# A change to a kernel

A Trainium2 kernel in raw Bass. Each change is traced through the code before it is run; then its result is given, and at the end why.

## The inputs

From the reference program:

~~~python
kernel_name = 'mk_perceiver_d4_seqx_r4_58e76d'
~~~

The reference program's inputs, by name, type and shape:

~~~text
x: float32 [8, 64, 256]
ctx_1024: float32 [8, 1601, 256]
mask_BxS2_bf1: bool [8, 1601]
mask_1x1xSxS2_fk1: float32 [1, 1, 64, 1601]
mask_BxSxS2_ff0: float32 [8, 64, 1601]
L0_xattn_ln_x_g: float32 [256]
L0_xattn_ln_x_b: float32 [256]
L0_xattn_ln_l_g: float32 [256]
L0_xattn_ln_l_b: float32 [256]
L0_xattn_qn_g: float32 [64]
L0_xattn_kn_g: float32 [64]
L0_xattn_Wq: float32 [256, 1024]
L0_xattn_Wkv: float32 [256, 2048]
L0_xattn_Wout: float32 [1024, 256]
L0_xattn_bout: float32 [256]
L0_attn_Wq: float32 [256, 256]
L0_attn_bq: float32 [256]
L0_attn_Wk: float32 [256, 256]
L0_attn_bk: float32 [256]
L0_attn_Wv: float32 [256, 256]
L0_attn_bv: float32 [256]
L0_attn_Wo: float32 [256, 256]
L0_attn_bo: float32 [256]
L0_ffn_Wr: float32 [256, 8]
L0_ffn_br: float32 [8]
L0_ffn_W1: float32 [8, 256, 256]
L0_ffn_b1: float32 [8, 256]
L0_ffn_W2: float32 [8, 256, 256]
L0_ffn_b2: float32 [8, 256]
L1_xattn_wq: float32 [256, 256]
L1_xattn_bq: float32 [256]
L1_xattn_wk: float32 [256, 256]
L1_xattn_bk: float32 [256]
L1_xattn_wv: float32 [256, 256]
L1_xattn_bv: float32 [256]
L1_xattn_wo: float32 [256, 256]
L1_xattn_bo: float32 [256]
L1_attn_ln_g: float32 [256]
L1_attn_ln_b: float32 [256]
L1_attn_f_in_w: float32 [1024, 256]
L1_attn_f_conv_w: float32 [512, 4]
L1_attn_f_conv_b: float32 [512]
L1_attn_f_xproj_w: float32 [96, 512]
L1_attn_f_dt_w: float32 [512, 64]
L1_attn_f_dt_b: float32 [512]
L1_attn_f_Alog: float32 [512, 16]
L1_attn_f_D: float32 [512]
L1_attn_f_out_w: float32 [256, 512]
L1_attn_b_in_w: float32 [1024, 256]
L1_attn_b_conv_w: float32 [512, 4]
L1_attn_b_conv_b: float32 [512]
L1_attn_b_xproj_w: float32 [96, 512]
L1_attn_b_dt_w: float32 [512, 64]
L1_attn_b_dt_b: float32 [512]
L1_attn_b_Alog: float32 [512, 16]
L1_attn_b_D: float32 [512]
L1_attn_b_out_w: float32 [256, 512]
L1_ffn_gate_w: float32 [8, 256]
L1_ffn_gate_b: float32 [8]
L1_ffn_w1: float32 [8, 256, 1024]
L1_ffn_b1: float32 [8, 1024]
L1_ffn_w3: float32 [8, 256, 1024]
L1_ffn_b3: float32 [8, 1024]
L1_ffn_w2: float32 [8, 512, 256]
L1_ffn_b2: float32 [8, 256]
L1_ffn_sw1: float32 [256, 1024]
L1_ffn_sb1: float32 [1024]
L1_ffn_sw3: float32 [256, 1024]
L1_ffn_sb3: float32 [1024]
L1_ffn_sw2: float32 [512, 256]
L1_ffn_sb2: float32 [256]
L2_xattn_Wq: float32 [256, 256]
L2_xattn_Wk: float32 [256, 256]
L2_xattn_Wv: float32 [256, 256]
L2_attn_in_proj_w: float32 [512, 256]
L2_attn_conv_w: float32 [256, 4]
L2_attn_conv_b: float32 [256]
L2_attn_x_proj_w: float32 [33, 256]
L2_attn_A_log: float32 [256, 16]
L2_attn_D_param: float32 [256]
L2_attn_out_proj_w: float32 [256, 256]
L2_ffn_Wr: float32 [256, 8]
L2_ffn_br: float32 [8]
L2_ffn_W1: float32 [8, 256, 1024]
L2_ffn_b1: float32 [8, 1024]
L2_ffn_W2: float32 [8, 1024, 256]
L2_ffn_b2: float32 [8, 256]
L3_xattn_Wq: float32 [256, 256]
L3_xattn_bq: float32 [256]
L3_xattn_Wk: float32 [256, 256]
L3_xattn_bk: float32 [256]
L3_xattn_Wv: float32 [256, 256]
L3_xattn_bv: float32 [256]
L3_xattn_Wp: float32 [256, 256]
L3_xattn_bp: float32 [256]
L3_attn_Wq: float32 [256, 256]
L3_attn_Wk: float32 [256, 64]
L3_attn_Wv: float32 [256, 64]
L3_attn_Wo: float32 [256, 256]
L3_ffn_W_qkv: float32 [256, 768]
L3_ffn_b_qkv: float32 [768]
L3_ffn_W_gate: float32 [256, 8]
L3_ffn_b_gate: float32 [8]
L3_ffn_W_experts: float32 [8, 256, 256]
L3_ffn_b_experts: float32 [8, 256]
~~~

## The kernel

This version passes the check below. Parts that the changes do not touch are left out, as marked.

~~~python
from contextlib import ExitStack, contextmanager
import numpy as np
import concourse.bass as bass
from concourse import mybir
P = 128
B, S, D = 8, 64, 256
N = B * S
NT = N // P
KT = D // P
CTX = 1601
CT = -(-CTX // P)
CLAST = CTX - (CT - 1) * P
# ... lines 13 to 33 left out
        self.eng, self.sem, self.n, self.i = eng, sem, 0, None
# ... lines 35 to 53 left out
def take_wait(L, n=0):
    L.nc.vector.memset(L.unused[:, n:n + 1], 0.0)
class Layer:
    def __init__(self, nc, ctx, aps):
        self.nc, self.aps = nc, aps
        def sb(name, shape, dt=F32):
            return ctx.enter_context(nc.sbuf_tensor(name, shape, dt))
        self.x = sb("x_tok", [P, NT, D])
        self.z = sb("z_tok", [P, NT, D])
        self.zT = sb("z_feat", [P, KT, N])
# ... lines 64 to 69 left out
        self.weights = [sb("weights_a", [P, WCOLS[0]]), sb("weights_b", [P, WCOLS[1]])]
# ... lines 71 to 77 left out
        def sem(n):
            return ctx.enter_context(nc.semaphore(n))
        self.routed_layers = 0
        self.ctx_ahead_loaded = sem("ctx_ahead_loaded")
# ... lines 82 to 87 stand in the diff
C_IDENT, C_FLIP, C_FOLD, C_HEADS, C_PAIR, C_HALF, C_CAUSAL, C_IOTA = 0, 128, 256, 320, 328, 360, 362, 426
C_NONHEAD, C_BLK64, C_BLK16 = 434, 434, 562
C_ALIBI = 690
C_PARITY = 690 + 16 * S
# ... lines 92 to 131 left out
def norm_vector(L, dve, chain, ln_stats_ready, rstd_ready, z_ready, z=None):
# ... lines 133 to 141 left out
    for h in range(2):
# ... lines 143 to 146 left out
        last.then_inc(z_ready, 1)
def norm_scalar(L, act, ln_stats_ready, rstd_ready, twice=False):
    nc = L.nc
    for h in range(2):
        rstd = L.rstd[:, 2 * h:2 * h + 2]
        act.wait_ge(ln_stats_ready, h + 1)
        nc.scalar.activation(rstd, L.mv[:, 2 * h:2 * h + 2, 1], ACT.Ln, scale=1.0 + EPS if twice else 1.0,
                             bias=L.eps[:, 1:2] if twice else L.eps[:, 0:1]).then_inc(rstd_ready, 1)
        act.wait_ge(rstd_ready, 2 * h + 1)
        nc.scalar.activation(rstd, rstd, ACT.Exp, scale=-0.5).then_inc(rstd_ready, 1)
def keep_busy(L, bank, n, cols=512):
    for _ in range(n):
        L.nc.tensor.matmul(bank[:, 0:cols], L.ident, L.const[:, 0:cols], start=True, stop=True)
def turn_tensor(L, pe, wide, zT_turned, z_ready, z=None):
    nc = L.nc
    z = z or L.z
    for h in range(2):
        pe.wait_ge(z_ready, h + 1)
        for k in range(KT):
            for t in (2 * h, 2 * h + 1):
                c = k * 2 * P + (t % 2) * P
                last = nc.tensor.transpose(wide[:, h, c:c + P], z[:, t, k * P:(k + 1) * P], L.ident)
        last.then_inc(zT_turned, 1)
def turned_half(wide, h):
    return wide[:, h, :].rearrange("p (k n) -> p k n", k=KT)
def self_attention(L, nc, name, w, off, scale, bias_cols, mask, turn_out, w_ready):
    with ExitStack() as ctx:
        def sb(n, shape, dt=F32):
            return ctx.enter_context(nc.sbuf_tensor(name + n, shape, dt))
        def sem(n):
            s = ctx.enter_context(nc.semaphore(name + n))
            sems.append(s)
            return s
        sems = []
        ps = ctx.enter_context(nc.psum_tensor(name + "banks", [P, 8, 512], F32))
        wq, wk, wv, wo = (w[:, o:o + KT * D].rearrange("p (k n) -> p k n", k=KT) for o in off)
        bq, bk, bv, bo = bias_cols or (None, None, None, None)
        qd = sb("q_of_head", [P, KT, B, 2, S])
        kT = sb("kT", [P, KT, N])
# ... lines 186 to 197 left out
        z_ready = sem("z_ready")
        hs_ready = sem("head_scale_ready")
        zT_turned = sem("zT_turned")
        zT_ready = sem("zT_ready")
# ... lines 202 to 226 left out
        with nc.Block() as block:
# ... lines 228 to 231 left out
            def _(dve):
# ... lines 233 to 241 left out
                dve.wait_ge(zT_turned, 2)
                nc.vector.tensor_copy(L.zT[:, :, N // 2:N], turned_half(ps, 1)).then_inc(zT_ready, 1)
# ... lines 244 to 258 left out
                else:
                    nc.vector.tensor_copy(kT[:, 1, :], ps[:, 7, :]).then_inc(qk_dve, 1)
# ... lines 261 to 310 left out
            def _(act):
                norm_scalar(L, act, ln_stats_ready, rstd_ready)
                act.wait_ge(zT_turned, 1)
                nc.scalar.activation(L.zT[:, :, 0:N // 2], turned_half(ps, 0), ACT.Copy).then_inc(zT_ready, 1)
# ... lines 315 to 327 left out
                if bk is not None:
                    nc.scalar.activation(kT[:, 0, :], ps[:, 5, :], ACT.Identity,
                                         bias=w[:, bk:bk + 1]).then_inc(qk_act, 1)
                else:
                    nc.scalar.activation(kT[:, 0, :], ps[:, 5, :], ACT.Copy).then_inc(qk_act, 1)
# ... lines 333 to 362 left out
            def _(pe):
# ... lines 364 to 367 left out
                pe.wait_ge(zT_ready, 2)
# ... lines 369 to 442 left out
def attention_and_experts(L, nc, w, w_ready, at):
    name, scale = "L3_ffn_", HD ** -0.5
    with ExitStack() as ctx:
        def sb(n, shape, dt=F32):
            return ctx.enter_context(nc.sbuf_tensor(name + n, shape, dt))
        def sem(n):
            s = ctx.enter_context(nc.semaphore(name + n))
            sems.append(s)
            return s
        sems = []
        ps = ctx.enter_context(nc.psum_tensor(name + "banks", [P, 8, 512], F32))
        wq, wk, wv = (w[:, at[n]:at[n] + KT * D].rearrange("p (k n) -> p k n", k=KT) for n in ("Wq", "Wk", "Wv"))
        wr = w[:, at["Wr"]:at["Wr"] + KT * E].rearrange("p (k n) -> p k n", k=KT)
        bq, bk, bv = (at[n] for n in ("bq", "bk", "bv"))
# ... lines 457 to 467 left out
        kT = sb("kT", [P, KT, N])
# ... lines 469 to 480 left out
        z_ready = sem("z_ready")
        hs_ready = sem("head_scale_ready")
        zT_turned = sem("zT_turned")
        zT_ready = sem("zT_ready")
# ... lines 485 to 522 left out
        with nc.Block() as block:
# ... lines 524 to 530 left out
            def _(dve):
# ... lines 532 to 539 left out
                dve.wait_ge(zT_turned, 2)
                nc.vector.tensor_copy(L.zT[:, :, N // 2:N], turned_half(ps, 1)).then_inc(zT_ready, 1)
# ... lines 542 to 553 left out
                nc.vector.tensor_scalar(kT[:, 1, :], ps[:, 7, :], w[:, bk + 1:bk + 2], None, ALU.add).then_inc(qk_dve, 1)
# ... lines 555 to 614 left out
            def _(act):
                norm_scalar(L, act, ln_stats_ready, rstd_ready)
                act.wait_ge(zT_turned, 1)
                nc.scalar.activation(L.zT[:, :, 0:N // 2], turned_half(ps, 0), ACT.Copy).then_inc(zT_ready, 1)
# ... lines 619 to 629 left out
                nc.scalar.activation(kT[:, 0, :], ps[:, 5, :], ACT.Identity, bias=w[:, bk:bk + 1]).then_inc(qk_act, 1)
# ... lines 631 to 674 left out
            def _(pe):
# ... lines 676 to 679 left out
                pe.wait_ge(zT_ready, 2)
# ... lines 681 to 697 left out
                def scores(half_n, k):
                    for t in (2 * half_n, 2 * half_n + 1):
                        for b in range(2):
                            tok = t * P + b * S
                            for j in range(4):
                                c = (t % 2) * 256 + (k * 2 + b) * S
                                last = nc.tensor.matmul(ps[:, j, c:c + S],
                                                        qd[32 * j:32 * j + 32, k, 2 * t + b, :, :].rearrange("p h s -> p (h s)"),
                                                        kT[32 * j:32 * j + 32, k, tok:tok + S], start=True, stop=True)
                    return last
                def expert(e):
# ... lines 709 to 711 left out
                    for t in range(NT):
                        for k in range(KT):
                            last = nc.tensor.matmul(y_view(e)[:, t, :], L.zT[:, k, t * P:(t + 1) * P],
# ... lines 715 to 781 left out
def load_l2_ahead(L, sp, part):
    if part < 2:
        sp.dma_start(L.ctx_ahead[part], L.aps["ctx_feat"][part].rearrange("(k p) n -> p k n", p=P)
                     ).then_inc(L.ctx_ahead_loaded, 16)
# ... lines 786 to 791 stand in the diff
CHUNKS = [(c, min(512, CTX - c)) for c in range(0, CTX, 512)]
def load_ctx_tok(sp, dst, src, sem):
    full = (CT - 1) * P
    sp.dma_start(dst[:, 0:CT - 1, :], src[0:full, :].rearrange("(t p) d -> p t d", p=P)).then_inc(sem, 16)
    sp.dma_start(dst[0:CLAST, CT - 1, :], src[full:CTX, :]).then_inc(sem, 16)
def tile_rows(t):
    return CLAST if t == CT - 1 else P
def l2_xattn(L, nc, w, w_ready, at):
    name = "L2_xattn_"
    PAIRS = B // 2
    RING = 4
    FEAT = 4
    HALVES = [(0, 7), (7, CT)]
    GROUPS = [(0, 4), (4, 4), (8, 4), (12, 1)]
    with ExitStack() as ctx:
        sems = []
        def sb(n, shape, dt=F32):
            return ctx.enter_context(nc.sbuf_tensor(name + n, shape, dt))
        def sem(n):
            s = ctx.enter_context(nc.semaphore(name + n))
            sems.append(s)
            return s
        ps = ctx.enter_context(nc.psum_tensor(name + "banks", [P, 8, 512], F32))
        wq, wk, wv = (w[:, at[n]:at[n] + KT * D].rearrange("p (k n) -> p k n", k=KT) for n in ("Wq", "Wk", "Wv"))
        qT = L.z[:, :, :].rearrange("p t d -> p (t d)").rearrange("p (k n) -> p k n", k=KT)
        oT = L.zT
        q2T = sb("q_by_Wk", [P, KT, N])
        cT = L.ctx_ahead + [sb("ctx_feat_%d" % n, [P, KT, CTX]) for n in range(2, FEAT)]
        ck = [sb("ctx_tok_%d" % n, [P, CT, D]) for n in range(RING)]
        mk = [L.mask_ahead, sb("mask_1", [P, CTX])]
        sc = sb("scores", [P, CTX])
        mx = sb("max", [P, len(CHUNKS)])
# ... lines 824 to 831 left out
        z_ready = sem("z_ready")
        zT_turned = sem("zT_turned")
        zT_ready = sem("zT_ready")
        q_projected = sem("q_projected")
# ... lines 836 to 838 left out
        mask_loaded = [sem("mask_loaded_%d" % n) for n in range(2)]
# ... lines 840 to 850 left out
        with nc.Block() as block:
            @block.sync
            def _(sp):
                def load_feat(b):
                    if b >= FEAT:
                        sp.wait_ge(scored, (b - FEAT) // 2 + 1)
                    sp.dma_start(cT[b % FEAT][:, :, :], L.aps["ctx_feat"][b].rearrange("(k p) n -> p k n", p=P)
                                 ).then_inc(cT_loaded[b % FEAT], 16)
                def load_tok(u):
                    for h, (a, c) in enumerate(HALVES):
                        for j in range(2):
# ... lines 862 to 864 left out
                            sp.dma_start(ck[b % RING][:, a:c, :], L.aps["ctx_tok_by_row"][b, :, a:c, :]
                                         ).then_inc(ck_loaded[b % RING][h], 16)
                def load_mask(u):
                    if u >= 2:
                        sp.wait_ge(s_taken, u - 1)
                    for j in range(2):
                        sp.dma_start(mk[u % 2][j * S:(j + 1) * S, :], L.aps["mask_BSS2"][2 * u + j]
                                     ).then_inc(mask_loaded[u % 2], 16)
# ... lines 873 to 880 left out
            def _(dve):
                chain = Chain(dve, dve_chain)
                norm_vector(L, dve, chain, ln_stats_ready, rstd_ready, z_ready)
                dve.wait_ge(zT_turned, 2)
                nc.vector.tensor_copy(L.zT[:, :, N // 2:N], turned_half(ps, 1)).then_inc(zT_ready, 1)
                def scores_taken(u):
                    if u == 0:
                        dve.wait_ge(L.ctx_ahead_loaded, 64)
                    else:
                        dve.wait_ge(mask_loaded[u % 2], 32 * ((u - 1) // 2) + 32)
# ... lines 891 to 921 left out
            def _(act):
                nc.scalar.preload_act_table_set("natural_log_exp_and_others")
                norm_scalar(L, act, ln_stats_ready, rstd_ready)
                act.wait_ge(zT_turned, 1)
                nc.scalar.activation(L.zT[:, :, 0:N // 2], turned_half(ps, 0), ACT.Copy).then_inc(zT_ready, 1)
                for m in range(KT):
                    act.wait_ge(q_projected, m + 1)
                    nc.scalar.activation(qT[:, m, :], ps[:, 2 + m, :], ACT.Copy).then_inc(q_ready, 1)
                for m in range(KT):
                    act.wait_ge(q_projected, KT + m + 1)
# ... lines 932 to 950 left out
            def _(pe):
# ... lines 952 to 955 left out
                pe.wait_ge(zT_ready, 2)
                for n, (wt, src, bank) in enumerate(((wq, L.zT, 2), (wk, qT, 0))):
                    pe.wait_ge(q_ready, 2 * n)
                    for m in range(KT):
# ... lines 960 to 962 left out
                        last.then_inc(q_projected, 1)
# ... lines 964 to 1034 left out
def l0_xattn(L, nc, w, w_ready, at):
    name = "L0_xattn_"
    INNER, DH = 1024, 64
# ... lines 1038 to 1056 left out
    with ExitStack() as ctx:
        sems = []
        def sb(n, shape, dt=F32):
            return ctx.enter_context(nc.sbuf_tensor(name + n, shape, dt))
        def sem(n):
            s = ctx.enter_context(nc.semaphore(name + n))
            sems.append(s)
            return s
        wide, bS, bO, bT = psum4(nc, ctx, name)
        wq, wk, wv = (w[:, at[n]:at[n] + KT * INNER].rearrange("p (k n) -> p k n", k=KT) for n in ("Wq", "Wk", "Wv"))
# ... lines 1067 to 1100 left out
        z_ready = sem("z_ready")
        zT_turned = sem("zT_turned")
        zT_ready = sem("zT_ready")
# ... lines 1104 to 1106 left out
        q_projected = sem("q_projected")
# ... lines 1108 to 1112 left out
        ctx_loaded = [sem("ctx_loaded_%d" % n) for n in range(2)]
        mask_loaded = sem("mask_loaded")
# ... lines 1115 to 1167 left out
        with nc.Block() as block:
            @block.sync
            def _(sp):
                near = (TILES - 1) * P
                def load_ctx(b):
# ... lines 1173 to 1178 left out
                    sp.dma_start(xn[b % 2][:, 0:TILES - 1, 0:D], far).then_inc(ctx_loaded[b % 2], 16)
                    sp.dma_start(xn[b % 2][0:NEAR, TILES - 1, 0:D], rows[near:CTX, :]).then_inc(ctx_loaded[b % 2], 16)
                def load_feat(b):
# ... lines 1182 to 1185 left out
                    sp.dma_start(xnT[b % 2][:, :, SCORES:CTX + 1], feat[:, :, FIRST:CTX]).then_inc(feat_loaded[b % 2], 16)
# ... lines 1187 to 1200 left out
                def load_mask(b):
                    if b >= 1:
                        sp.wait_ge(mask_ready, 2 * b)
                    for c, n in enumerate((FIRST, CTX - FIRST)):
                        row = L.aps["mask_BS2"][b:b + 1, c * FIRST:c * FIRST + n]
                        sp.dma_start(mrow8[c * S:(c + 1) * S, 0:n], row.broadcast_to([S, n])).then_inc(mask_loaded, 16)
# ... lines 1207 to 1244 left out
            def _(dve):
                chain = Chain(dve, dve_chain)
                def ctx_stats(b, tiles):
                    if tiles[0] == 0:
                        dve.wait_ge(ctx_loaded[b % 2], 32 * (b // 2) + 32)
# ... lines 1250 to 1281 left out
                dve.wait_ge(zT_turned, 2)
                for k in range(KT):
                    nc.vector.tensor_scalar(L.zT[:, k, N // 2:N], turned_half(wide, 1)[:, k, :],
                                            w[:, at["ln_l_gc"] + k:at["ln_l_gc"] + k + 1],
                                            w[:, at["ln_l_bc"] + k:at["ln_l_bc"] + k + 1], ALU.mult, ALU.add
                                            ).then_inc(zT_ready, 1)
# ... lines 1288 to 1443 left out
            def _(pool):
# ... lines 1445 to 1453 left out
                def mask_row(b):
                    if b:
                        pool.wait_ge(xn_ready, 3 * b + 3)
                    pool.wait_ge(mask_loaded, 32 * b + 32)
# ... lines 1458 to 1493 left out
            def _(act):
# ... lines 1495 to 1497 left out
                act.wait_ge(zT_turned, 1)
                for k in range(KT):
                    nc.scalar.activation(L.zT[:, k, 0:N // 2], turned_half(wide, 0)[:, k, :], ACT.Identity,
                                         scale=w[:, at["ln_l_gc"] + k:at["ln_l_gc"] + k + 1],
                                         bias=w[:, at["ln_l_bc"] + k:at["ln_l_bc"] + k + 1]).then_inc(zT_ready, 1)
# ... lines 1503 to 1514 left out
                def keys_turned(k, x):
# ... lines 1516 to 1518 left out
                    nc.scalar.activation(xnT[0][:, k, a:a + n * P], bT[:, 0, 0:n * P], ACT.Identity,
                                         scale=w[:, at["ln_x_gc"] + k:at["ln_x_gc"] + k + 1],
                                         bias=w[:, at["ln_x_bc"] + k:at["ln_x_bc"] + k + 1]).then_inc(xT_act, 1)
                for p in range(NQ):
                    act.wait_ge(q_projected, p + 1)
# ... lines 1524 to 1534 left out
                nc.scalar.activation(xnT[0][:, :, CTX + 1:KC], L.zT[:, :, 0:S - 1], ACT.Copy).then_inc(xT_act, 1)
# ... lines 1536 to 1606 left out
            def _(pe):
                pe.wait_ge(L.const_loaded, 16)
                turn_tensor(L, pe, wide, zT_turned, z_ready)
                pe.wait_ge(zT_ready, 4)
                pe.wait_ge(L.wq_loaded, 16)
                def project_q(p):
# ... lines 1613 to 1617 left out
                    last.then_inc(q_projected, 1)
# ... lines 1619 to 1734 left out
                def apply_v(s):
                    p = s % NQ
                    pe.wait_ge(ohT_ready, s + 1)
                    for k in range(KT):
                        for j in range(4):
                            c = 2 * p * DH + 32 * j
                            h = j // 2
                            last = nc.tensor.matmul(bO[32 * j:32 * (j + 1), 256:256 + S], wv[:, k, c:c + 32],
# ... lines 1743 to 1747 left out
                for s in range(STEPS + 2):
                    b, p = divmod(s, NQ)
# ... lines 1750 to 1786 left out
def l1_xattn(L, nc, w, w_ready, at):
    name = "L1_xattn_"
    QUADS = B * KT
    KU, VU = KT * len(CHUNKS), -(-CT // 2)
    UNITS = KU + VU
    SPARE_BANKS = (4, 6, 7)
    RING = 5
    TILE_ORDER = [CT - 1, *range(CT - 1)]
# ... lines 1795 to 1800 stand in the diff
            return ctx.enter_context(nc.sbuf_tensor(name + n, shape, dt))
        def sem(n):
            s = ctx.enter_context(nc.semaphore(name + n))
            sems.append(s)
            return s
# ... lines 1806 to 1812 stand in the diff
        qd = sb("q_of_head", [P, KT, B, 2, S])
        hs = sb("head_scale", [P, 2])
        hb = sb("head_bias", [P, KT, 2])
        sc = sb("scores", [P, 4, CTX])
        mx = sb("max", [P, 4, len(CHUNKS)])
# ... lines 1818 to 1830 left out
        z_ready = sem("z_ready")
        zT_turned = sem("zT_turned")
        zT_ready = sem("zT_ready")
        hs_ready = sem("head_scale_ready")
        q_projected = sem("q_projected")
        q_act = sem("q_act_ready")
        q_dve = sem("q_dve_ready")
        mask_loaded = sem("mask_loaded")
        ctx_loaded = [sem("ctx_loaded_%d" % n) for n in range(2)]
        unit_projected = sem("unit_projected")
        unit_ready = sem("unit_ready")
# ... lines 1842 to 1846 left out
        turned = sem("probs_turned")
        pT_ready = sem("probsT_ready")
        weighed = sem("weighed")
        att_ready = sem("att_ready")
# ... lines 1851 to 1856 stand in the diff
                return range(b * UNITS + KU, (b + 1) * UNITS)
            return range((b + 1) * UNITS, (b + 1) * UNITS + KU) if b + 1 < B else range(0)
        uses = [("unit", i) for i in range(KU)]
        for s in range(QUADS + 1):
            if s >= 1:
                uses += [("turn", CT * (s - 1) + n) for n in range(CT)]
            if s < QUADS:
                uses += [("unit", i) for i in units_of(s)]
        bank_of = {use: SPARE_BANKS[n % 3] for n, use in enumerate(uses)}
        bank_user_before = {use: uses[n - 3] for n, use in enumerate(uses) if n >= 3}
        def unit(i):
            b, u = divmod(i, UNITS)
            return b, u, bank_of["unit", i]
# ... lines 1870 to 1883 stand in the diff
                chain = Chain(dve, dve_chain)
                norm_vector(L, dve, chain, ln_stats_ready, rstd_ready, z_ready)
                dve.wait_ge(w_ready[0], w_ready[1])
                chain(nc.vector.tensor_scalar(hs[:, :], L.parity, HD ** -0.5, None, ALU.mult))
# ... lines 1888 to 1890 left out
                dve.wait_ge(zT_turned, 2)
                nc.vector.tensor_copy(L.zT[:, :, N // 2:N], turned_half(ps, 1)).then_inc(zT_ready, 1)
                dve.wait_ge(mask_loaded, 32)
                chain(nc.vector.tensor_scalar(mk[:, :], mk[:, :], -1e9, None, ALU.mult))
                dve.wait_ge(q_projected, 2)
# ... lines 1896 to 1898 left out
                def unit_taken(i):
                    b, u, bank = unit(i)
                    dve.wait_ge(unit_projected, i + 1)
                    if u < KU:
                        m, c = divmod(u, len(CHUNKS))
                        a, n = CHUNKS[c]
                        nc.vector.tensor_scalar(kT[:, m, a:a + n], ps[:, bank, 0:n], w[:, at["bk"] + m:at["bk"] + m + 1],
                                                None, ALU.add).then_inc(unit_ready, 1)
                    else:
                        v = u - KU
                        n = min(2, CT - 2 * v)
                        r = tile_rows(2 * v)
                        nc.vector.tensor_copy(V[0:r, 2 * v:2 * v + n, :],
                                              ps[0:r, bank, 0:n * D].rearrange("p (a n) -> p a n", n=D)).then_inc(unit_ready, 1)
                def scores_taken(s):
                    for i, c in enumerate(CHUNK_ORDER):
                        a, n = CHUNKS[c]
                        dve.wait_ge(scored, 4 * s + i + 1)
                        take_wait(L)
                        for j in range(4):
                            nc.vector.tensor_tensor_reduce(sc[:, j, a:a + n], ps[:, j, 0:n], mk[:, a:a + n], 1.0, -3.0e38,
# ... lines 1920 to 1930 left out
                def attended(s):
                    b, g = divmod(s, KT)
                    dve.wait_ge(weighed, CT * (s + 1))
                    chain(nc.vector.tensor_copy(rs_of[:, :], ps[:, 5, P:2 * P]))
                    chain(nc.vector.tensor_tensor(out[:, :, :].rearrange("p h s -> p (h s)"), ps[:, 5, 0:P], rs_of[:, :],
                                                  ALU.mult))
                    chain(nc.vector.tensor_scalar(even[:, :], out[:, 0, :], L.parity[:, 0:1],
                                                  w[:, at["bv"] + g:at["bv"] + g + 1], ALU.mult, ALU.add))
# ... lines 1939 to 1950 stand in the diff
                    if s >= 1:
# ... lines 1952 to 1957 stand in the diff
                                inverse_sums(s)
                        if not units:
                            inverse_sums(s)
                for half in range(2):
                    dve.wait_ge(projected, half + 1)
                    nc.vector.tensor_tensor(L.x[:, 2 * half:2 * half + 2, :], L.x[:, 2 * half:2 * half + 2, :],
                                            ps[:, half, :].rearrange("p (b n) -> p b n", n=D), ALU.add)
            @block.scalar
# ... lines 1966 to 1978 stand in the diff
                        r = tile_rows(t)
                        act.wait_ge(turned, i + 1)
                        if i >= RING:
                            act.wait_ge(weighed, i - RING + 1)
                        nc.scalar.activation(pT[0:r, i % RING, :, :],
                                             ps[0:r, bank_of["turn", i], :].rearrange("p (a n) -> p a n", n=P), ACT.Copy).then_inc(pT_ready, 1)
                def exponentials(s):
# ... lines 1986 to 1988 left out
                    for j in range(4):
                        nc.scalar.activation(sc[:, j, :], sc[:, j, :], ACT.Exp, bias=nm[:, j:j + 1],
                                             accum_out=sm[:, j:j + 1]).then_inc(exp_ready, 1)
                for s in range(QUADS + 1):
                    if s >= 1:
                        weights_turned(s - 1)
                    if s < QUADS:
# ... lines 1996 to 2011 stand in the diff
                        if kind == "unit":
                            pe.wait_ge(unit_ready, i + 1)
                        else:
# ... lines 2015 to 2037 stand in the diff
                    if i == 0:
                        pe.wait_ge(unit_ready, b * UNITS + 4 * (g + 1))
                    pe.wait_ge(s_taken, 4 * (4 * s + i))
                    for j in range(4):
                        last = nc.tensor.matmul(ps[:, j, 0:n],
                                                qd[32 * j:32 * j + 32, g, b, :, :].rearrange("p h s -> p (h s)"),
                                                kT[32 * j:32 * j + 32, g, a:a + n], start=True, stop=True)
                    last.then_inc(scored, 1)
                def turn_weights(s, n):
# ... lines 2047 to 2052 left out
                    for j in range(4):
                        last = nc.tensor.transpose(ps[0:r, bank_of["turn", i], j * P:(j + 1) * P], sc[:, j, t * P:t * P + r], L.ident)
# ... lines 2055 to 2062 left out
                def weigh(s, n):
                    b, g = divmod(s, KT)
# ... lines 2065 to 2067 left out
                    if n == 0:
                        spread_inverse_sums(s)
                        pe.wait_ge(unit_ready, (b + 1) * UNITS)
                    pe.wait_ge(pT_ready, i + 1)
                    for j in range(4):
                        c = P * g + 32 * j
# ... lines 2074 to 2080 stand in the diff
                for s in range(QUADS + 1):
                    n = done = 0
                    for i, c in enumerate(CHUNK_ORDER):
                        while s >= 1 and n < TURNED_BEFORE[i]:
# ... lines 2085 to 2091 left out
                    if s < QUADS:
                        for i in units_of(s):
                            project_unit(i)
# ... lines 2095 to 2103 left out
def l3_xattn(L, nc, w, w_ready, at):
# ... lines 2105 to 2108 left out
    ALL = B * NG
    LAG = 3
    with ExitStack() as ctx:
        sems = []
        def sb(n, shape, dt=F32):
            return ctx.enter_context(nc.sbuf_tensor(name + n, shape, dt))
        def sem(n):
            s = ctx.enter_context(nc.semaphore(name + n))
            sems.append(s)
            return s
        ps = ctx.enter_context(nc.psum_tensor(name + "banks", [P, 8, 512], F32))
        wq, wk, wv, wp = (w[:, at[n]:at[n] + KT * D].rearrange("p (k n) -> p k n", k=KT)
                          for n in ("Wq", "Wk", "Wv", "Wp"))
        bq = w[:, at["bq"]:at["bq"] + D]
        bk = w[:, at["bk"]:at["bk"] + D]
        blk = L.const[:, C_BLK16:C_BLK16 + P]
        cT = sb("ctx_feat", [P, 2, KT, CTX])
# ... lines 2126 to 2141 left out
        z_ready = sem("z_ready")
        zT_turned = sem("zT_turned")
        zT_ready = sem("zT_ready")
        q_projected = sem("q_projected")
# ... lines 2146 to 2182 left out
        with nc.Block() as block:
# ... lines 2184 to 2199 left out
            def _(dve):
# ... lines 2201 to 2203 left out
                dve.wait_ge(zT_turned, 2)
                nc.vector.tensor_copy(L.zT[:, :, N // 2:N], turned_half(ps, 1)).then_inc(zT_ready, 1)
                dve.wait_ge(w_ready[0], w_ready[1])
                dve.wait_ge(q_projected, 1)
# ... lines 2208 to 2296 left out
            def _(act):
                nc.scalar.preload_act_table_set("natural_log_exp_and_others")
                norm_scalar(L, act, ln_stats_ready, rstd_ready)
                act.wait_ge(zT_turned, 1)
                nc.scalar.activation(L.zT[:, :, 0:N // 2], turned_half(ps, 0), ACT.Copy).then_inc(zT_ready, 1)
# ... lines 2302 to 2319 left out
            def _(pe):
# ... lines 2321 to 2324 left out
                pe.wait_ge(zT_ready, 2)
# ... lines 2326 to 2330 left out
                last.then_inc(q_projected, 1)
# ... lines 2332 to 2404 left out
                pe.wait_ge(oT_ready, B)
# ... lines 2406 to 2415 left out
def mamba(L, nc, name, w, at, w_ready, DI, R, b_row, turns, twice):
# ... lines 2417 to 2432 left out
    with ExitStack() as ctx:
        sems = []
        def sb(n, shape, dt=F32):
            return ctx.enter_context(nc.sbuf_tensor(name + n, shape, dt))
        def sem(n):
            s = ctx.enter_context(nc.semaphore(name + n))
            sems.append(s)
            return s
# ... lines 2441 to 2462 left out
        z_ready = sem("z_ready")
        first_rstd_ready = sem("first_rstd_ready")
        zT_turned = sem("zT_turned")
        zT_ready = sem("zT_ready")
# ... lines 2467 to 2500 left out
        with nc.Block() as block:
# ... lines 2502 to 2517 left out
            def _(dve):
# ... lines 2519 to 2521 left out
                for part in range(2):
                    dve.wait_ge(zT_turned, part + 1)
# ... lines 2524 to 2531 left out
                    last.then_inc(zT_ready, 1)
                if twice:
                    for k in range(KT):
                        g, b = at["ln_g"] + k, at["ln_b"] + k
                        turned = banks[:, 0:2, k * 2 * P:(k + 1) * 2 * P].rearrange("p h (b s) -> p h b s", s=S)
                        nc.vector.tensor_scalar(zT2[:, k, :].rearrange("p (h b s) -> p h b s", h=2, s=S),
                                                turned[:, :, :, ::-1],
                                                w[:, g:g + 1], w[:, b:b + 1], ALU.mult, ALU.add
                                                ).then_inc(zT_ready, 1)
# ... lines 2541 to 2619 left out
            def _(act):
# ... lines 2621 to 2632 left out
                for d, pre in enumerate(turns):
# ... lines 2634 to 2648 left out
                    for q in range(PC):
# ... lines 2650 to 2657 left out
                        nc.scalar.activation(part, part, ACT.Ln, bias=1.0).then_inc(dt_logs_ready, 1)
# ... lines 2659 to 2714 left out
            def _(pe):
# ... lines 2716 to 2767 left out
                pe.wait_ge(zT_ready, KT)
                for m in range(MT):
                    project(0, m, 0)
                if ND > 1:
                    pe.wait_ge(zT_ready, 2 * KT)
# ... lines 2773 to 2863 left out
    ps = logit_ps.rearrange("p (t e) -> p t e", e=E)
# ... lines 2865 to 2881 left out
        last = nc.vector.max(mx8[:, t, :], sel[:, t, :])
    chain(last)
    for t in range(NT):
        last = nc.vector.max_index(ix8[:, t, :], mx8[:, t, :], sel[:, t, :])
# ... lines 2886 to 2900 left out
def route_vector(L, nc, dve, chain, T, logit_ps, counts_ps, w, at, kind, sems):
# ... lines 2902 to 2904 left out
    ps = logit_ps.rearrange("p (t e) -> p t e", e=E)
    iota = L.const[:, C_IOTA:C_IOTA + E].unsqueeze(1).broadcast_to([P, NT, E])
    if "br" in at:
        bias = w[:, at["br"]:at["br"] + E]
# ... lines 2909 to 2923 left out
        last = nc.vector.max(mx8[:, t, :], sel[:, t, :])
    chain(last)
    for t in range(NT):
        last = nc.vector.max_index(ix8[:, t, :], mx8[:, t, :], sel[:, t, :])
# ... lines 2928 to 2930 left out
        last = nc.vector.tensor_tensor(choice[:, c, :, :], iota, b8(ixf[:, :, c]), ALU.is_equal)
# ... lines 2932 to 2954 left out
        last = nc.vector.tensor_tensor(gates[:, c, :, :], choice[:, c, :, :], base[:, :, :], ALU.mult)
# ... lines 2956 to 2964 left out
        last = nc.vector.tensor_tensor(gates[:, c, :, :], choice[:, c, :, :], comb[:, :, :], ALU.mult)
    chain(last)
    chain(nc.vector.tensor_reduce(pos_f[:, :, :], gates[:, :, :, :], AX.X, ALU.add))
def routed_experts(L, nc, name, w, at, w_ready, kind, src, F, swiglu, shared):
# ... lines 2969 to 2972 left out
    use, L.routed_layers = L.routed_layers, L.routed_layers + 1
    with ExitStack() as ctx:
        sems = []
        def sb(n, shape, dt=F32):
            return ctx.enter_context(nc.sbuf_tensor(name + n, shape, dt))
        def sem(n):
            s = ctx.enter_context(nc.semaphore(name + n))
            sems.append(s)
            return s
        ps = ctx.enter_context(nc.psum_tensor(name + "banks", [P, 8, 512], F32))
# ... lines 2983 to 3015 left out
        z_ready = sem("z_ready")
        zT_turned = sem("zT_turned")
        zT_ready = sem("zT_ready")
# ... lines 3019 to 3072 left out
        with nc.Block() as block:
# ... lines 3074 to 3112 left out
            def _(pool):
                pool.wait_ge(slots_filled, 16)
                pool.wait_ge(pos_ready, 1)
                pool.wait_ge(z_ready, 2)
# ... lines 3117 to 3131 left out
            def _(dve):
# ... lines 3133 to 3135 left out
                dve.wait_ge(zT_turned, 2)
                nc.vector.tensor_copy(L.zT[:, :, N // 2:N], turned_half(ps, 1)).then_inc(zT_ready, 1)
# ... lines 3138 to 3161 left out
                def features(j):
                    dve.wait_ge(x_turned, j + 1)
                    if j >= 2:
                        dve.wait_ge(projected, G * (j - 1))
                    nc.vector.tensor_copy(xT[:, j % 2, :, :], xps).then_inc(xT_ready, 1)
# ... lines 3167 to 3205 left out
            def _(act):
                norm_scalar(L, act, ln_stats_ready, rstd_ready)
                act.wait_ge(zT_turned, 1)
                nc.scalar.activation(L.zT[:, :, 0:N // 2], turned_half(ps, 0), ACT.Copy).then_inc(zT_ready, 1)
# ... lines 3210 to 3215 left out
                def shared_part():
                    act.wait_ge(shared_loaded, 32)
                    for m in range(MF):
                        for n in range(2):
# ... lines 3220 to 3224 left out
                            nc.scalar.activation(linS[:, pair % 2, :], S_PAIRS[pair % 3][0], ACT.Identity,
                                                 bias=wb[:, 2, c:c + 1]).then_inc(s_lin_ready, 1)
# ... lines 3227 to 3236 left out
                def swiglu_part(j, g):
# ... lines 3238 to 3241 left out
                    for c in range(4):
                        b = b1 + bias_of(g, c)
                        nc.scalar.activation(lin[:, n % 2, c, :], a_bank(j, g)[:, c, :], ACT.Identity,
                                             bias=wb[:, j % 3, b:b + 1]).then_inc(lin_ready, 1)
# ... lines 3246 to 3248 left out
                def relu_part(j, g):
# ... lines 3250 to 3252 left out
                    for c in range(4):
                        b = b1 + bias_of(g, c)
                        last = nc.scalar.activation(hT[:, j % 2, 4 * g + c, :], a_bank(j, g)[:, c, :], ACT.Relu,
                                                    bias=wb[:, j % 3, b:b + 1])
# ... lines 3257 to 3271 left out
            def _(pe):
# ... lines 3273 to 3275 left out
                pe.wait_ge(zT_ready, 2)
# ... lines 3277 to 3376 left out
                if not shared:
                    keep_busy(L, ps[:, 3, :], 10)
# ... lines 3379 to 3390 left out
def slot_experts(L, nc, name, w, at, w_ready, src):
# ... lines 3392 to 3395 left out
    with ExitStack() as ctx:
        sems = []
        def sb(n, shape, dt=F32):
            return ctx.enter_context(nc.sbuf_tensor(name + n, shape, dt))
        def sem(n):
            s = ctx.enter_context(nc.semaphore(name + n))
            sems.append(s)
            return s
        ps = ctx.enter_context(nc.psum_tensor(name + "banks", [P, 8, 512], F32))
# ... lines 3405 to 3418 left out
        z_ready = sem("z_ready")
        zT_turned = sem("zT_turned")
        zT_ready = sem("zT_ready")
# ... lines 3422 to 3453 left out
        with nc.Block() as block:
            @block.sync
            def _(sp):
                L.load_next_weights(sp)
# ... lines 3458 to 3463 stand in the diff
                norm_vector(L, dve, chain, ln_stats_ready, rstd_ready, z_ready)
                dve.wait_ge(zT_turned, 2)
                nc.vector.tensor_copy(L.zT[:, :, N // 2:N], turned_half(ps, 1)).then_inc(zT_ready, 1)
                dve.wait_ge(w_ready[0], w_ready[1])
                dve.wait_ge(logits_ready, 1)
                b8 = lambda a: a.unsqueeze(2).broadcast_to([P, NT, E])
                over_t = lambda c: w[:, c:c + E].unsqueeze(1).broadcast_to([P, NT, E])
                iota = L.const[:, C_IOTA:C_IOTA + E].unsqueeze(1).broadcast_to([P, NT, E])
# ... lines 3472 to 3525 left out
            def _(act):
                norm_scalar(L, act, ln_stats_ready, rstd_ready)
                act.wait_ge(zT_turned, 1)
                nc.scalar.activation(L.zT[:, :, 0:N // 2], turned_half(ps, 0), ACT.Copy).then_inc(zT_ready, 1)
# ... lines 3530 to 3536 left out
                for h in range(2):
                    act.wait_ge(projected, 2 * h + 1)
                    for e in range(h * HE, (h + 1) * HE):
                        c = (e - h * HE) * C
                        last = nc.scalar.activation(hT[:, 0, e * C:(e + 1) * C], hidden_bank(h, 0)[:, c:c + C], ACT.Relu,
                                                    bias=we[:, e, ob:ob + 1])
                    last.then_inc(hidden_act, 1)
            @block.tensor
            def _(pe):
# ... lines 3546 to 3548 left out
                pe.wait_ge(zT_ready, 2)
# ... lines 3550 to 3612 left out
        self.at, self.n, self.parts = {}, 0, []
    def add(self, name, cols, make):
        self.at[name] = self.n
# ... lines 3616 to 3629 left out
        k.add(n, KT, lambda i, n=n: _col(i["L0_attn_" + n]))
# ... lines 3631 to 3691 left out
        k.add(name, KT, lambda i, n=n: _col(i["L3_ffn_b_qkv"][n * D:(n + 1) * D]))
# ... lines 3693 to 3704 left out
        add = lambda n: np.concatenate([i["L1_ffn_" + n], i["L1_ffn_s" + n][None]], axis=0)
# ... lines 3706 to 3722 left out
        k.add(n, D, lambda i, n=n: _bc(i["L3_xattn_" + n]))
# ... lines 3724 to 3729 left out
        k.add(n, KT, lambda i, n=n: _col(i["L1_xattn_" + n]))
# ... lines 3731 to 3739 left out
        k.add(n, KT, lambda i, n=n: _col(i["L1_attn_" + n]))
# ... lines 3741 to 3777 left out
        k.add(n, 1, lambda i, n=n: np.concatenate([g(i, n), g(i, n)]).reshape(P, 1))
# ... lines 3779 to 3783 left out
        k.add(n, D, lambda i, n=n: _bc(g(i, n)))
# ... lines 3785 to 3791 left out
def program(nc, aps, out, layers):
    with ExitStack() as ctx:
        L = Layer(nc, ctx, aps)
        L.x_loaded, L.small_loaded, L.const_loaded, L.wq_loaded, L.rest_loaded = (
            ctx.enter_context(nc.semaphore(n)) for n in ("x_loaded", "small_loaded", "const_loaded", "wq_loaded", "rest_loaded"))
# ... lines 3797 to 3799 left out
        def load_weights(eng, n):
            cols = packs[n][1].n
            eng.dma_start(L.weights[n % 2][:, 0:cols], aps["w_" + packs[n][0]]).then_inc(weights_loaded[n % 2], 16)
        def load_first(sp, part):
            at, cols = packs[0][1].at, packs[0][1].n
            source = aps["w_" + packs[0][0]]
            def columns(a, c, sem):
                sp.dma_start(L.weights[0][:, a:c], source[:, a:c]).then_inc(sem, 16)
            if part == "x":
                sp.dma_start(L.x[:, :, :], aps["x"].rearrange("(t p) d -> p t d", p=P)).then_inc(L.x_loaded, 16)
                columns(0, at["Wq"], L.small_loaded)
                sp.dma_start(L.const[:, 0:C_ALIBI], aps["const"][:, 0:C_ALIBI]).then_inc(L.const_loaded, 16)
                columns(at["Wq"], at["Wk"], L.wq_loaded)
            if part == "rest":
                sp.dma_start(L.const[:, C_ALIBI:], aps["const"][:, C_ALIBI:]).then_inc(L.rest_loaded, 16)
                columns(at["Wk"], at["Wv"], L.rest_loaded)
                columns(at["Wv"], cols, weights_loaded[0])
        L.load_first = load_first
# ... lines 3818 to 3828 left out
def kernel(_layers=None, **inputs):
# ... lines 3830 to 3840 left out
    aps = {n: nc.dram_tensor("in_" + n, a.shape, mybir.dt.from_np(a.dtype), kind="ExternalInput").ap()
# ... lines 3842 to 3855 left out
~~~

## The check

Each version is built for the chip and then run in the instruction-level simulator with its race detector on. The run must end, and the outputs must be finite and agree with the reference within bounds. A version can fail by a data race, a semaphore race, a deadlock, NaN or inf, wrong values, a read of memory that it has not written, or a refusal by the build. The simulator fills memory that was never written with NaN and refuses most reads of bytes that still belong to an earlier tile. The race detector takes semaphore waits and drains, with what follows from them, as order. Queue order serves between TensorE's matmuls and transposes, except in the row-tile case below; on another engine it does not order a compute instruction's write after an earlier compute instruction's read, whatever the distance. It also counts as data races, when nothing orders them, two engines on one PSUM bank and 32-partition quadrant, reads included; two matmuls from different row tiles of one tiling mode into one bank and quadrant; and two Pool instructions in which different Q7 cores both read or both write the same 16 partitions, the cores being counted from each operand's start partition. A wait on an engine's compute instruction covers its earlier compute instructions. Most reads of SBUF or PSUM bytes last written under another tensor's name are refused, padding included.

## Change 1, to the kernel above

~~~diff
--- before.py
+++ after.py
@@ -82,6 +82,8 @@
         c = L2_WEIGHT_COLS + KT * CTX * np.arange(3)
         self.ctx_ahead = [self.weights[0][:, c[n]:c[n + 1]].rearrange("p (k n) -> p k n", k=KT) for n in range(2)]
         self.mask_ahead = self.weights[0][:, c[2]:c[2] + CTX]
+        self.l1_ctx_ahead_loaded = sem("l1_ctx_ahead_loaded")
+        self.l1_ctx_ahead = self.weights[0][:, c[1]:c[2]].rearrange("p (k n) -> p k n", k=KT)
         self.scattered = sem("slots_scattered")
         self.y_stored = [sem("slots_stored_%d" % s) for s in range(3)]
         self.y_gathered = [sem("slots_gathered_%d" % t) for t in range(NT)]
@@ -786,6 +788,8 @@
     else:
         for j in range(2):
             sp.dma_start(L.mask_ahead[j * S:(j + 1) * S, :], L.aps["mask_BSS2"][j]).then_inc(L.ctx_ahead_loaded, 16)
+def load_l1_ahead(L, sp):
+    sp.dma_start(L.l1_ctx_ahead, L.aps["ctx_feat"][0].rearrange("(k p) n -> p k n", p=P)).then_inc(L.l1_ctx_ahead_loaded, 16)
 def end_layer(nc, sems):
     nums = sorted(s.num if hasattr(s, "num") else s for s in sems)
     nc.all_engine_barrier(sems_to_clear=range(nums[0], nums[-1] + 1))
@@ -1795,6 +1799,7 @@
     CHUNK_ORDER = (3, 0, 1, 2)
     TURNED_BEFORE = (1, 5, 9, 13)
     WEIGHED_AFTER = (0, 5, 9, 13)
+    HEAD_UNITS = (2, 3)
     with ExitStack() as ctx:
         sems = []
         def sb(n, shape, dt=F32):
@@ -1806,7 +1811,7 @@
         ps = ctx.enter_context(nc.psum_tensor(name + "banks", [P, 8, 512], F32))
         wq, wk, wv, wo = (w[:, at[n]:at[n] + KT * D].rearrange("p (k n) -> p k n", k=KT)
                           for n in ("wq", "wk", "wv", "wo"))
-        cT = [sb("ctx_feat_%d" % n, [P, KT, CTX]) for n in range(2)]
+        cT = [L.l1_ctx_ahead] + [sb("ctx_feat_%d" % n, [P, KT, CTX]) for n in range(2)]
         kT = sb("kT", [P, KT, CTX])
         V = sb("V", [P, CT, D])
         mk = sb("mask", [P, CTX])
@@ -1851,6 +1856,8 @@
         projected = sem("projected")
         def by_batch(a):
             return a.rearrange("p (b s) -> p b s", s=S)
+        def features(b):
+            return cT[0 if b == 0 else 1 + (b - 1) % 2]
         def units_of(s):
             b, g = divmod(s, KT)
             if g == 0:
@@ -1870,14 +1877,15 @@
         with nc.Block() as block:
             @block.sync
             def _(sp):
-                for b in range(B):
-                    if b >= 2:
+                for h in range(2):
+                    sp.dma_start(mk[h * S:(h + 1) * S, :], L.aps["mask_SS2"]).then_inc(mask_loaded, 16)
+                for b in range(1, B):
+                    if b >= 3:
                         sp.wait_ge(unit_projected, (b - 1) * UNITS)
-                    sp.dma_start(cT[b % 2][:, :, :], L.aps["ctx_feat"][b].rearrange("(k p) n -> p k n", p=P)
-                                 ).then_inc(ctx_loaded[b % 2], 16)
-                    if b == 0:
-                        for h in range(2):
-                            sp.dma_start(mk[h * S:(h + 1) * S, :], L.aps["mask_SS2"]).then_inc(mask_loaded, 16)
+                    sp.dma_start(features(b)[:, :, :], L.aps["ctx_feat"][b].rearrange("(k p) n -> p k n", p=P)
+                                 ).then_inc(ctx_loaded[(b - 1) % 2], 16)
+                    if b == 2:
+                        sp.wait_ge(unit_projected, UNITS)
                         L.load_next_weights(sp)
             @block.vector
             def _(dve):
@@ -1939,12 +1947,9 @@
                     nc.vector.scalar_tensor_tensor(aT[:, g, b * S:(b + 1) * S], out[:, 1, :], L.parity[:, 1:2], even[:, :],
                                                    ALU.mult, ALU.add).then_inc(att_ready, 1)
                 nc.vector.memset(ones[:, :], 1.0)
-                for i in range(KU):
-                    unit_taken(i)
-                    if i == 3:
-                        chain(nc.vector.tensor_tensor(L.x[:, :, :], L.x[:, :, :],
-                                                      w[:, at["bo"]:at["bo"] + D].unsqueeze(1).broadcast_to([P, NT, D]),
-                                                      ALU.add))
+                chain(nc.vector.tensor_tensor(L.x[:, :, :], L.x[:, :, :],
+                                              w[:, at["bo"]:at["bo"] + D].unsqueeze(1).broadcast_to([P, NT, D]),
+                                              ALU.add))
                 for s in range(QUADS + 1):
                     if s < QUADS:
                         scores_taken(s)
@@ -1952,6 +1957,8 @@
                         attended(s - 1)
                     if s < QUADS:
                         units = units_of(s)
+                        if s == 0:
+                            dve.wait_ge(unit_ready, KU)
                         for n, i in enumerate(units):
                             unit_taken(i)
                             if n == 5:
@@ -1966,13 +1973,26 @@
             def _(act):
                 nc.scalar.preload_act_table_set("natural_log_exp_and_others")
                 norm_scalar(L, act, ln_stats_ready, rstd_ready)
+                act.wait_ge(w_ready[0], w_ready[1])
+                def first_keys(i):
+                    m, c = divmod(i, len(CHUNKS))
+                    a, n = CHUNKS[c]
+                    act.wait_ge(unit_projected, i + 1)
+                    nc.scalar.activation(kT[:, m, a:a + n], ps[:, bank_of["unit", i], 0:n], ACT.Identity,
+                                         bias=w[:, at["bk"] + m:at["bk"] + m + 1]).then_inc(unit_ready, 1)
+                for i in range(HEAD_UNITS[0]):
+                    first_keys(i)
                 act.wait_ge(zT_turned, 1)
                 nc.scalar.activation(L.zT[:, :, 0:N // 2], turned_half(ps, 0), ACT.Copy).then_inc(zT_ready, 1)
+                for i in range(*HEAD_UNITS):
+                    first_keys(i)
                 act.wait_ge(hs_ready, 1)
                 act.wait_ge(q_projected, 1)
                 for h in range(2):
                     nc.scalar.activation(qd[:, 0, :, h, :], by_batch(ps[:, 2, :]), ACT.Identity, bias=hb[:, 0, h:h + 1],
                                          scale=hs[:, h:h + 1]).then_inc(q_act, 1)
+                for i in range(HEAD_UNITS[1], KU):
+                    first_keys(i)
                 def weights_turned(s):
                     for n, t in enumerate(TILE_ORDER):
                         i = CT * s + n
@@ -1996,16 +2016,6 @@
                         exponentials(s)
             @block.tensor
             def _(pe):
-                keep_busy(L, ps[:, 7, :], 1)
-                keep_busy(L, ps[:, 7, :], 1, 128)
-                turn_tensor(L, pe, ps, zT_turned, z_ready)
-                pe.wait_ge(w_ready[0], w_ready[1])
-                pe.wait_ge(zT_ready, 2)
-                for m in range(KT):
-                    for k in range(KT):
-                        last = nc.tensor.matmul(ps[:, 2 + m, :], wq[:, k, m * P:(m + 1) * P],
-                                                L.zT[:, k, :], start=(k == 0), stop=(k == KT - 1))
-                    last.then_inc(q_projected, 1)
                 def wait_for_bank(use):
                     if use in bank_user_before:
                         kind, i = bank_user_before[use]
@@ -2015,23 +2025,37 @@
                             pe.wait_ge(pT_ready, i + 1)
                 def project_unit(i):
                     b, u, bank = unit(i)
-                    if u == 0:
-                        pe.wait_ge(ctx_loaded[b % 2], 16 * (b // 2) + 16)
+                    if i == 0:
+                        pe.wait_ge(w_ready[0], w_ready[1])
+                        pe.wait_ge(L.l1_ctx_ahead_loaded, 16)
+                    elif u == 0:
+                        pe.wait_ge(ctx_loaded[(b - 1) % 2], 16 * ((b - 1) // 2) + 16)
                     wait_for_bank(("unit", i))
                     if u < KU:
                         m, c = divmod(u, len(CHUNKS))
                         a, n = CHUNKS[c]
                         for k in range(KT):
                             last = nc.tensor.matmul(ps[:, bank, 0:n], wk[:, k, m * P:(m + 1) * P],
-                                                    cT[b % 2][:, k, a:a + n], start=(k == 0), stop=(k == KT - 1))
+                                                    features(b)[:, k, a:a + n], start=(k == 0), stop=(k == KT - 1))
                     else:
                         for t in range(2 * (u - KU), min(2 * (u - KU) + 2, CT)):
                             r = tile_rows(t)
                             for k in range(KT):
                                 last = nc.tensor.matmul(ps[0:r, bank, (t % 2) * D:(t % 2 + 1) * D],
-                                                        cT[b % 2][:, k, t * P:t * P + r], wv[:, k, :],
+                                                        features(b)[:, k, t * P:t * P + r], wv[:, k, :],
                                                         start=(k == 0), stop=(k == KT - 1))
                     last.then_inc(unit_projected, 1)
+                for i in range(HEAD_UNITS[0]):
+                    project_unit(i)
+                turn_tensor(L, pe, ps, zT_turned, z_ready)
+                for i in range(*HEAD_UNITS):
+                    project_unit(i)
+                pe.wait_ge(zT_ready, 2)
+                for m in range(KT):
+                    for k in range(KT):
+                        last = nc.tensor.matmul(ps[:, 2 + m, :], wq[:, k, m * P:(m + 1) * P],
+                                                L.zT[:, k, :], start=(k == 0), stop=(k == KT - 1))
+                    last.then_inc(q_projected, 1)
                 def scores(s, i, c):
                     b, g = divmod(s, KT)
                     a, n = CHUNKS[c]
@@ -2074,7 +2098,7 @@
                         last = nc.tensor.matmul(ps[32 * j:32 * j + 32, 5, 0:P], V[0:r, t, c:c + 32], pT[0:r, i % RING, j, :],
                                                 start=(n == 0), stop=(n == CT - 1), tile_position=(0, 32 * j))
                     last.then_inc(weighed, 1)
-                for i in range(KU):
+                for i in range(HEAD_UNITS[1], KU):
                     project_unit(i)
                 pe.wait_ge(q_act, 2)
                 pe.wait_ge(q_dve, 2)
@@ -3458,6 +3482,7 @@
                 for h in range(2):
                     sp.dma_start(we[:, h * HE:(h + 1) * HE, :], src[h * HE:(h + 1) * HE].rearrange("e p c -> p e c")
                                  ).then_inc(expert_loaded[h], 16)
+                load_l1_ahead(L, sp)
             @block.vector
             def _(dve):
                 chain = Chain(dve, dve_chain)
~~~

### Trace

**Step 1. Hunks.**
- `Layer`: new semaphore `l1_ctx_ahead_loaded`; view `l1_ctx_ahead` = `weights[0][:, c[1]:c[2]]`, 3202 columns, the bytes of `ctx_ahead[1]`.
- `load_l1_ahead`: DMA of `ctx_feat[0]` into that view, +16.
- `HEAD_UNITS = (2, 3)`; `cT` has three entries; `features(b)` selects one.
- Sync: mask first, b = 1..7 on `ctx_loaded[(b - 1) % 2]`, `load_next_weights` at b = 2 behind `unit_projected >= UNITS`.
- Vector: `unit_taken(0..7)` removed, `bo` add unconditional, new `wait_ge(unit_ready, KU)`.
- Scalar: `w_ready` wait, `first_keys(0..7)` reads banks 4, 6, 7, writes `kT`, increments `unit_ready`.
- Tensor: `keep_busy` removed; units 0, 1, the turn, unit 2, Q projection, units 3..7.
- `slot_experts`: calls `load_l1_ahead`.

**Step 2. Numbers.** KT = 2, CT = 13, CHUNKS has 4 entries (512, 512, 512, 65), KU = 8, VU = 7, UNITS = 15, QUADS = 16. Units 0..7 take banks 4, 6, 7, 4, 6, 7, 4, 6; unit i ≥ 3 waits `unit_ready >= i - 2`. The turn uses banks 0, 1, Q uses 2, 3.

**Step 3. Does the head deadlock?** PE: units 0, 1 (need `w_ready`, the ahead load), turn (`z_ready`), unit 2 (no earlier bank user), `zT_ready >= 2`, Q, unit 3. ACT: `norm_scalar`, keys 0, 1, `zT_turned >= 1`, copy, key 2, `hs_ready`, `q_projected >= 1`, `qd`, keys 3..7. `z_ready` depends on `norm_scalar`, which precedes every new ACT wait. ACT's `zT` copy needs units 0, 1 and the turn, all ahead of PE's `zT_ready` wait. Key 2 needs unit 2, issued before that wait. Unit 3 needs count 1, unit 4 count 2, unit 5 count 3 (key 2), unit 6 count 4 (key 3, needs unit 3), unit 7 count 5. Every edge points backward, so the head runs through.

**Step 4. Bank conflicts.** ACT reads bank 4 after `unit_projected >= 1`; PE next writes bank 4 in unit 3 after `unit_ready >= 1`, which is that read's increment. While ACT reads 4 or 6, PE writes 6, 0, 1, 7, 2, 3, never the bank being read. Unit 8 (bank 7) waits 6, key 5; unit 9 (bank 4) waits 7, key 6; unit 10 (bank 6) waits 8, key 7. The removed `keep_busy` carried no wait. The removed `w_ready` wait returns at `i == 0`, ahead of the `wq` reads.

**Step 5. Two engines on `unit_ready`: is a count ambiguous?** ACT gives increments 1..8; Vector's first is `unit_taken(8)`, placed after `dve.wait_ge(unit_ready, KU)`. Counts 1..8 therefore come from ACT only, and count i + 1 still means unit i. `scores` at s = 0 waits 4 (keys 0..3, `kT[:, 0]`), at s = 1 waits 8 (`kT[:, 1]`), at s = 2 waits 15 + 4 = 19, units 15..18. That wait can be met: `scores_taken(0)` needs `scored`, which follows units 0..7 on PE, and ACT's keys 3..7 need no Vector work beyond `hs_ready`.

**Step 6. `kT` rewrite by Vector.** Units 15..22 overwrite what ACT wrote. Vector's wait on 8 orders ACT's writes before them. PE's reads in `scores` of s = 0, 1 precede units 15.. in PE order, and `unit_projected >= i + 1` covers them. ACT reads PSUM and an SBUF fp32 bias column, a form the Trainium skill's "ScalarE: Activation LUTs" gives as a per-partition pointer operand; `act.wait_ge(w_ready[0], w_ready[1])` precedes that read.

**Step 7. Feature ring.** b = 1 → `cT[1]`, `ctx_loaded[0]` = 16; b = 2 → `cT[2]`, `ctx_loaded[1]` = 16; b = 3 → `cT[1]`, 32; b = 7 → `cT[1]`, 64. PE waits `16 * ((b - 1) // 2) + 16`: 16, 16, 32, and 64 for b = 7, matching. Reload at b = 3 waits `unit_projected >= 30`: units 0..29, so batch 1 (15..29) is fully read. At b = 7 the wait is 90, batch 5 ends at unit 89. Can 30 be reached without b = 3? Unit 29 is a V unit of batch 1 at s = 2 and reads `cT[1]` only. Unit 30 needs b = 2, issued without a wait. One DMA per semaphore is in flight, since DMA b + 2 waits on units that consumed DMA b. `mask_loaded` still totals 32.

**Step 8. Removed Vector block.** Its waits `unit_projected >= 1..8` go. The `bo` add reads `w` after Vector's `w_ready` wait. Its write of `L.x` follows `norm_vector`'s reads of `L.x` on the same engine, where queue order gives no write-after-read order. Vector has by then waited on `zT_turned >= 2` (PE, after `z_ready >= 2`, raised by the last instruction of each norm half) and `q_projected >= 2`. A wait on that instruction covers its earlier ones, which orders those reads. The `chain` after the add orders it before the final residual adds.

**Step 9. The ahead load into `weights[0]`.** Three writers or readers can meet these bytes.
- Does `load_next_weights` in `l1_xattn` overwrite them? `load_weights` writes `weights[n % 2][:, 0:cols]`. It now stands behind `sp.wait_ge(unit_projected, UNITS)`; units 0..14 are all the reads of `features(0)`. The count 15 is reached at s = 0 with no dependence on sync.
- Does the view overlap the pack that `slot_experts` is reading, the pack it is loading, or `l1_xattn`'s own `w`? The view starts at `L2_WEIGHT_COLS + 3202`. The layer order, pack widths and parity are left out. An overlap exists only if a `weights[0]` pack live in those two layers exceeds that column. The printed lines show none.
- Does `load_l2_ahead` part 1 write the same bytes early? Its callers are left out. It is not called in the printed sync block of `l1_xattn`, and `end_layer` is an all-engine barrier.

The name is `weights_a` for both the DMA write and PE's read, and the DMA fills all 128 × 2 × 1601 elements. If `slot_experts` precedes `l1_xattn` and runs once, the count is exactly 16; if it does not precede it, PE would hang at unit 0. The semaphore is allocated in `Layer`, below the range that `end_layer` clears for a layer's own `sems`, so the 16 survives the barrier even if the DMA lands late.

**Step 10. Space.** `cT` still allocates two tiles; one semaphore is added.

**Step 11. Weighing.** No fault follows from the printed lines: counts, banks and ring slots agree at first, middle and last trips. The riskiest new access is PE's read of `L.l1_ctx_ahead`, closed on the fill side by `pe.wait_ge(L.l1_ctx_ahead_loaded, 16)` and on the overwrite side by `sp.wait_ge(unit_projected, UNITS)`. The remaining risk is an overlap with a weight pack, whose widths are left out; it would show as a data race. The forecast is a pass.

Verdict before the run: it passes the check (chance of passing: 77 in 100).

### Result

The version passed the check. It also gave the right result on a Trainium2 chip.

## Why change 1 passed

A near version failed with a semaphore race:

~~~text
SemaphoreRace: DVE (I-10711) increments semaphore 243:L1_xattn_unit_ready from 8 to 9 and is not ordered after PE (I-12400)'s wait for it >= 7, which can be met by Activation (I-11614) (incremented it to 7) and also by this update: on hardware the wait may pass after either.
~~~

From that version to this one:

~~~diff
--- before.py
+++ after.py
@@ -1958,4 +1958,6 @@
                     if s < QUADS:
                         units = units_of(s)
+                        if s == 0:
+                            dve.wait_ge(unit_ready, KU)
                         for n, i in enumerate(units):
                             unit_taken(i)
~~~

The change gives `unit_ready` two incrementing engines: ScalarE's `first_keys` supplies counts 1 to 8 (KU = 8), VectorE's `unit_taken` supplies 9 onward. In the kernel before the change VectorE alone incremented it, so queue order fixed the meaning of each count.

The rule behind the message, where the wait is `>=` and every increment is 1: an increment that a wait does not count must be ordered after that wait or after the increments that the wait counts. `dve.wait_ge(unit_ready, KU)` under `if s == 0` keeps it, because VectorE's first increment then follows all eight of ScalarE's.

The near version lacks those two lines. I-10711 takes the semaphore from 8 to 9, which is `unit_taken(8)`. I-12400, PE's wait for 7, is likely `wait_for_bank` of unit 9, whose bank 4 was last used by unit 6; I-11614 is then `first_keys(6)`. Unit 8 waits only for 6, and `unit_taken(8)` needs only `unit_projected >= 9` and `scores_taken(0)`, neither of which follows key 6. With ScalarE at 6, VectorE's increment can make 7, and unit 9 would write bank 4 while key 6 is unread or being read. The Trainium skill, "PSUM — Partial Sum Buffer", states that two engines on one bank and quadrant at the same time raise an error and mostly corrupt data. That outcome on a chip is not run.

The trace in hindsight. Step 5 decided it: it named the two engines on `unit_ready` and the line `dve.wait_ge(unit_ready, KU)`, the one the near version lacks. Two clauses of the trace are false, though their conclusions stand. Step 5 says keys 3..7 need no Vector work beyond `hs_ready`; they also need VectorE's `L.zT` copy, through `zT_ready >= 2` and `q_projected`, and that copy stands before the new wait. Step 9 says the count 15 is reached with no dependence on sync; VectorE waits for `mask_loaded >= 32` ahead of `unit_taken(8)`, whose increment unit 11 waits for, so the count needs the mask DMAs, which sync issues before `sp.wait_ge(unit_projected, UNITS)`. Step 4's "unit 9 (bank 4) waits 7, key 6" is likely the wait in the message, and it holds only through step 5's line.

Step 9 rested on left-out lines: pack widths, layer order and callers of `load_l2_ahead`. Step 8 rested on the left-out body of `norm_vector`. The simulator pass settles these for the check: no overlap with a live pack was reported and PE's wait for 16 was met. The chip run separately gave the right result.

To carry over. When a change moves some increments of a counting semaphore to a second engine, check for every wait value which increments can meet it. Look for a wait that places one engine's first increment after the other engine's last.
